# A change to a kernel

A Trainium2 kernel in raw Bass. Each change is traced through the code before it is run; then its result is given, and at the end why.

## The inputs

From the reference program:

~~~python
kernel_name = 'mk_decoder_postln_d1_seqx_r8_0f99c6'
~~~

The reference program's inputs, by name, type and shape:

~~~text
x: float32 [64, 64, 128]
ctx_1024: float32 [64, 64, 128]
L0_attn_W_dtw: float32 [64, 128]
L0_attn_W_dt: float32 [128, 64]
L0_attn_b_dt: float32 [128]
L0_attn_A_log: float32 [128, 16]
L0_attn_W_B: float32 [16, 128]
L0_attn_W_C: float32 [16, 128]
L0_attn_Dp: float32 [128]
L0_attn_ln_g: float32 [128]
L0_attn_ln_b: float32 [128]
L0_attn_W_out: float32 [128, 128]
L0_xattn_igate_kernel: float32 [384, 4]
L0_xattn_igate_bias: float32 [4]
L0_xattn_fgate_kernel: float32 [384, 4]
L0_xattn_fgate_bias: float32 [4]
L0_xattn_outnorm_scale: float32 [128]
L0_ffn_gate_w: float32 [128, 8]
L0_ffn_w1: float32 [8, 128, 512]
L0_ffn_w3: float32 [8, 128, 512]
L0_ffn_w2: float32 [8, 512, 128]
~~~

## The kernel

This version passes the check below. Parts that the changes do not touch are left out, as marked.

~~~python
import concourse.bass as bass
from concourse import mybir
from contextlib import ExitStack
def decoder_layer(nc, x_tok, x_T, ctx_tok, ctx_T, W_dtw_T, W_dt_T, b_dt, A_log, W_BC_T, Dp, ln_g, ln_b, W_out_T,
                  gate_kernel, gate_bias, outnorm, router_w, w1, w3, w2, out):
    f32, bf16, i32 = mybir.dt.float32, mybir.dt.bfloat16, mybir.dt.int32
    ALU, ACT, AX = mybir.AluOpType, mybir.ActivationFunctionType, mybir.AxisListType
    ds = bass.ds
    P = 128
    D, T = x_T.shape
    S = 64
    N = A_log.shape[1]
    R = W_dtw_T.shape[1]
    CH = 512
    NCH = T // CH
    TB = CH // P
    H = 4
    NT = T // P
    BIG = 1.0e30
    ctx = ExitStack()
    with ctx:
        def sb(name, shape, dt=f32):
            return ctx.enter_context(nc.sbuf_tensor(name, shape, dt))
        def pb(name, shape):
            return ctx.enter_context(nc.psum_tensor(name, shape, f32))
        def sem(name):
            return ctx.enter_context(nc.semaphore(name))
# ... lines 28 to 40 left out
        ident = sb("ident", [P, P])
# ... lines 42 to 48 left out
        eps5 = sb("eps5", [P, 1])
        PAD = CH
        xT = sb("xT", [D, T])
        dx = sb("dx", [D, T + PAD])
        decay = sb("decay", [D, T + PAD])
# ... lines 54 to 59 left out
        c_sb = sb("c_sb", [D, 2, CH])
        hc = sb("hc", [D, 2, CH])
# ... lines 62 to 66 left out
        st = sb("st", [P, TB, 6])
        mv = sb("mv", [P, TB, 2])
        lv = sb("lv", [P, TB])
        rstd = sb("rstd", [P, TB])
        st2 = sb("st2", [P, TB, 6])
        mv2 = sb("mv2", [P, TB, 2])
        lv2 = sb("lv2", [P, TB])
# ... lines 74 to 77 left out
        x1_all = sb("x1_all", [P, NCH + 1, TB, D])
        x1T_all = sb("x1T_all", [D, T + PAD])
# ... lines 80 to 107 left out
        sq = sb("sq", [P, TB * H, S // 2])
        flat3 = lambda v: v[:].rearrange("p a b -> p (a b)")
        pabs, pexp, plog, prel = flat3(hv), flat3(cen), flat3(sq), flat3(x1c)
# ... lines 111 to 137 stand in the diff
        pC = pb("pC", [P, 2, CH])
        py = pb("py", [P, CH])
        pq = pb("pq", [P, CH])
        ld_w, ld_x, ld_g = sem("ld_w"), sem("ld_x"), sem("ld_g")
        s_memset, s_const, s_const2 = sem("s_memset"), sem("s_const"), sem("s_const2")
        s_setup_pe, s_proj, s_aexp = sem("s_setup_pe"), sem("s_proj"), sem("s_aexp")
        s_A = sem("s_A")
        s_dtp, s_dts, s_pre, s_bcp = sem("s_dtp"), sem("s_dts"), sem("s_pre"), sem("s_bcp")
        s_abs, s_ex, s_log, s_rel, s_dl, s_dx, s_dec = (sem("s_abs"), sem("s_ex"), sem("s_log"), sem("s_rel"),
                                                        sem("s_dl"), sem("s_dx"), sem("s_dec"))
        s_b1, s_b2, s_b3, s_b4 = sem("s_b1"), sem("s_b2"), sem("s_b3"), sem("s_b4")
        B_ready, C_ready, a_ready, C_copied = sem("B_ready"), sem("C_ready"), sem("a_ready"), sem("C_copied")
        u_done, h_done, hc_done, y_acc = sem("u_done"), sem("h_done"), sem("hc_done"), sem("y_acc")
        y_copied, p_done, p_copied, st_done = sem("y_copied"), sem("p_done"), sem("p_copied"), sem("st_done")
        mv_done, lv_done, rs_done, z_done = sem("mv_done"), sem("lv_done"), sem("rs_done"), sem("z_done")
        xc_done = sem("xc_done")
        st2_done, mv2_done, lv2_done, rs2_done, x1_done = (sem("st2_done"), sem("mv2_done"), sem("lv2_done"),
                                                           sem("rs2_done"), sem("x1_done"))
        x1T_done, x1T_copied, g_done, g_copied = sem("x1T_done"), sem("x1T_copied"), sem("g_done"), sem("g_copied")
        ld_chunk, ld_ctx, x1_kept, x1T_kept = sem("ld_chunk"), sem("ld_ctx"), sem("x1_kept"), sem("x1T_kept")
        s_reset = sem("s_reset")
        s_bc = sem("s_bc")
        s_out = sem("s_out")
# ... lines 161 to 166 stand in the diff
        qk_done, lm1, lm2, D_done, C_done, av_done = (sem("qk_done"), sem("lm1"), sem("lm2"), sem("D_done"),
                                                      sem("C_done"), sem("av_done"))
        n_step, cen_done, sq_done, vsum_done, vlog_done, vrs_done = (sem("n_step"), sem("cen_done"), sem("sq_done"),
                                                                     sem("vsum_done"), sem("vlog_done"), sem("vrs_done"))
        sc_done, zb_done, mvb_done, lvb_done, rsb_done, x2_done = (sem("sc_done"), sem("zb_done"), sem("mvb_done"),
                                                                   sem("lvb_done"), sem("rsb_done"), sem("x2_done"))
# ... lines 173 to 186 stand in the diff
        @block.sync
# ... lines 188 to 193 stand in the diff
                             (gbias[:], gate_bias.broadcast_to([P, 2 * H]))):
                sp.dma_start(dst, src).then_inc(ld_w, 16)
            sp.dma_start(xT[:, :], x_T).then_inc(ld_x, 16)
            sp.dma_start(xbuf[:], x_blocks[:, 0]).then_inc(ld_chunk, 16)
            sp.dma_start(cT_st[:], ctx_T[:, 0:CH]).then_inc(ld_ctx, 16)
            sp.dma_start(onorm[:], outnorm.broadcast_to([P, D])).then_inc(ld_f, 16)
            sp.dma_start(rw[:], router_w).then_inc(ld_f, 16)
            sp.dma_start(w3_sb[:], w3.rearrange("e d f -> d e f")).then_inc(ld_f, 16)
# ... lines 202 to 224 left out
            with sp.Fori(0, NCH) as c:
# ... lines 226 to 228 left out
                sp.dma_start(x1Tc[:], x1T_all[:, ds(c * CH + CH, CH)]).then_inc(b_x1, 16)
                sp.dma_start(cTc[:], ctx_T[:, ds(c * CH, CH)]).then_inc(b_x1, 16)
                for j in range(2):
                    sp.dma_start(hc[:].rearrange("p a (m s) -> p (a m) s", s=S)[64 * j:64 * j + 64],
                                 m_v[j, ds(c, 1)].broadcast_to([64, TB * H, S])
                                 ).then_inc(b_mb, 16)
                for b in range(TB):
                    sp.dma_start(V1[:, H * b:H * b + H, 0:S // 2],
# ... lines 237 to 253 stand in the diff
            nc.gpsimd.memset(sel[:], 0.0).then_inc(s_memset, 1)
            nc.gpsimd.memset(eps5[:], 1e-5).then_inc(s_const, 1)
            pool.wait_ge(s_memset, 2)
            nc.gpsimd.affine_select(out=ident[:], in_=ident[:], compare_op=ALU.not_equal, fill=1.0, base=0,
                                    pattern=[[-1, P]], channel_multiplier=1).then_inc(s_const, 1)
            for part in range(3):
                pool.wait_ge(s_const, 2 + part)
                v = sel[2 * N * part:2 * N * (part + 1), :, :]
                nc.gpsimd.affine_select(out=v, in_=v, compare_op=ALU.not_equal, fill=1.0, base=0,
                                        pattern=[[-1, 2 * N], [0, P]], channel_multiplier=1).then_inc(s_const, 1)
# ... lines 264 to 277 left out
            with pool.Fori(0, NCH) as c:
                for n in range(N):
# ... lines 280 to 282 left out
                    pool.wait_ge(h_done, k + 1 + ONE)
                    pool.wait_ge(C_copied, k + 1)
                    pool.wait_ge(y_acc, k + 1)
                    nc.gpsimd.tensor_tensor(hc[:, n % 2], h[:, n % 2], c_sb[:, n % 2], ALU.mult).then_inc(hc_done, 1)
            residual(NCH)
            pool.wait_ge(hc_done, NCH * N + 2)
            nc.gpsimd.memset(tri[:], 1.0).then_inc(g_const, 1)
# ... lines 290 to 310 stand in the diff
                pool.wait_ge(lm2, c + ONE)
                nc.gpsimd.tensor_tensor(lmask.rearrange("p (m s) -> p m s", s=S), maskT[:].unsqueeze(1).to_broadcast(v16),
                                        mb.rearrange("p (m s) -> p m s", s=S), ALU.subtract).then_inc(lm1, 1)
                pool.wait_ge(cen_done, c + 1)
                nc.gpsimd.tensor_tensor(sq[:], cen[:], cen[:], ALU.mult).then_inc(sq_done, 1)
# ... lines 316 to 321 stand in the diff
            nc.tensor.matmul(pq[:, 0:D], center[:], gw[:], start=True, stop=True)
            nc.tensor.matmul(pq[:, D:2 * D], lnb_rep[:], wout[:], start=True, stop=True).then_inc(s_const2, 1)
            pe.wait_ge(s_proj, 1)
            pe.wait_ge(ld_x, 16)
            with pe.Fori(0, NCH) as c:
                x_c = xT[:, ds(c * CH, CH)]
                pe.wait_ge(s_dts, c + ONE)
                close_wait(pe)
# ... lines 330 to 382 left out
            with pe.Fori(0, NCH) as c:
                for n in range(N):
# ... lines 385 to 393 left out
                    if n == 0:
                        pe.wait_ge(y_copied, c + 1)
                        nc.tensor.matmul(py[:], diag_dp[:], xT[:, ds(c * CH, CH)], start=True, stop=False)
                    nc.tensor.matmul(py[:], ident[:], hc[:, n % 2], start=False, stop=(n == N - 1)).then_inc(y_acc, 1)
# ... lines 398 to 404 stand in the diff
            pe.wait_ge(gate_step, 5)
            nc.tensor.transpose(pC[:, 1, 0:P], mrow[:], ident[:]).then_inc(gate_step, 1)
            pe.wait_ge(E_ready, 1)
            HD = D // H
            with pe.Fori(0, NCH) as c:
                pe.wait_ge(b_x1, 48 * c + 48)
                pe.wait_ge(C_done, c + ONE)
# ... lines 412 to 424 left out
                for b in range(TB):
                    for j in range(2):
                        for hh in range(H):
                            m = b * H + hh
                            last = nc.tensor.matmul(pC[S * j:S * j + S, b // 2, ((b % 2) * H + hh) * (HD + 1):((b % 2) * H + hh + 1) * (HD + 1)],
                                                    Cm[S * j:S * j + S, m * S:m * S + S], V1[S * j:S * j + S, m],
                                                    start=True, stop=True)
                last.then_inc(av_done, 1)
# ... lines 433 to 470 stand in the diff
            act.wait_ge(ld_w, 16 * 11)
            nc.scalar.activation(Aneg[:], alog[:], ACT.Exp).then_inc(s_aexp, 1)
            with act.Fori(0, NCH) as c:
                act.wait_ge(s_dtp, c + 1)
                act.wait_ge(s_pre, c + ONE)
                nc.scalar.copy(dt_sb[:], pa[0:R, 0]).then_inc(s_dts, 1)
                act.wait_ge(s_rel, c + 1 + ONE)
                nc.scalar.activation(pabs, pB[:, 0], ACT.Abs, bias=bdt[:]).then_inc(s_abs, 1)
# ... lines 479 to 534 left out
            act.wait_ge(g_copied, NCH + 1 + ONE)
# ... lines 536 to 539 left out
            nc.scalar.activation(gexp[:], gabs[:], ACT.Exp, scale=-1.0).then_inc(act_step, 1)
            act.wait_ge(act_step, 2)
# ... lines 542 to 547 stand in the diff
                nc.scalar.activation(Dm, lmask, ACT.Exp).then_inc(D_done, 1)
                act.wait_ge(vsum_done, c + 1)
                nc.scalar.activation(vlog[:], vsum[:], ACT.Ln, scale=float(H) / D, bias=eps5[:]).then_inc(vlog_done, 1)
                act.wait_ge(vlog_done, c + 1)
                nc.scalar.activation(vrs[:], vlog[:], ACT.Exp, scale=-0.5).then_inc(vrs_done, 1)
                act.wait_ge(mvb_done, c + 1)
                nc.scalar.activation(lv[:], mv[:, :, 1], ACT.Ln, bias=eps5[:]).then_inc(lvb_done, 1)
# ... lines 555 to 573 stand in the diff
            dve.wait_ge(s_const, 9)
            nc.vector.memset(py[:], 0.0).then_inc(y_acc, 2)
            nc.vector.tensor_scalar(gw[:], wout[:], lng[:], None, ALU.mult)
            nc.vector.tensor_copy(lnb_rep[:], lnb[:].to_broadcast([D, P]))
            nc.vector.tensor_scalar(diag_dp[:], ident[:], dp[:], None, ALU.mult)
            nc.vector.tensor_copy(proj[:, D:2 * D], ident[:])
            nc.vector.tensor_tensor(gkv[:], gk[:, 1], gk[:, 2], ALU.add).then_inc(s_setup_pe, 1)
# ... lines 581 to 685 left out
            nc.vector.tensor_tensor(g_sb[:].rearrange(v3, h=H), gv[:, :, 0:H], pq[:, 0:NG].rearrange(v3, h=H),
                                    ALU.subtract).then_inc(gate_step, 1)
            dve.wait_ge(gate_step, 4)
            nc.vector.tensor_tensor_scan(mrow[:], fence[:], pC[:, 0, 0:P], 0.0, ALU.add, ALU.max).then_inc(gate_step, 1)
# ... lines 690 to 692 left out
            nc.vector.tensor_tensor(nlog[:], cs_sb[:], pC[:, 1, 0:NG], ALU.add).then_inc(gate_step, 1)
            dve.wait_ge(E_ready, 1)
# ... lines 695 to 700 stand in the diff
                lm = lmask.rearrange("p (m s) -> p m s", s=S)
                close_wait(dve)
                nc.vector.tensor_tensor(lm, lm, g_c, ALU.add).then_inc(lm2, 1)
                dve.wait_ge(D_done, c + 1)
                dve.wait_ge(qk_done, c + 1)
                scale = float(HD) ** -0.5
                for hh in range(H):
                    bank = (pa if hh < 2 else pB)[:, hh % 2, 0:TB * S].rearrange("p (b s) -> p b s", s=S)
# ... lines 709 to 744 left out
                for b in range(TB):
                    last = nc.vector.bn_stats(st[:, b], z[:, b])
                last.then_inc(stb_done, 1)
                dve.wait_ge(stb_done, c + 1)
                close_wait(dve)
                for b in range(TB):
                    last = nc.vector.bn_aggr(mv[:, b], st[:, b])
# ... lines 752 to 836 stand in the diff
    ("ctx_tok", lambda i: i["ctx_1024"].reshape(4096, 128)),
    ("ctx_T", lambda i: i["ctx_1024"].reshape(4096, 128).T),
    ("W_dtw_T", lambda i: i["L0_attn_W_dtw"].T),
    ("W_dt_T", lambda i: i["L0_attn_W_dt"].T),
# ... lines 841 to 875 left out
~~~

## The check

Each version is built for the chip and then run in the instruction-level simulator with its race detector on. The run must end, and the outputs must be finite and agree with the reference within bounds. A version can fail by a data race, a semaphore race, a deadlock, NaN or inf, wrong values, a read of memory that it has not written, or a refusal by the build. The simulator fills memory that was never written with NaN and refuses most reads of bytes that still belong to an earlier tile.

## Change 1, to the kernel above

~~~diff
--- before.py
+++ after.py
@@ -111,27 +111,67 @@
         delta = x1Tc[:]
         E, F = w1.shape[0], w1.shape[2]
         FB = F // P
-        x2_st = sb("x2_st", [P, TB, D])
+        K2 = 2
+        REG = T + P
+        NTIL = K2 * T // P + E
+        NTAB = NTIL + 1
+        SPARE = NTAB - K2 * T // P
+        ROW = D + 2
+        x2r = sb("x2r", [P, K2, TB, ROW])
         x2T_st = sb("x2T_st", [D, CH])
         rw = sb("rw", [D, E])
-        logits = sb("logits", [P, NCH, TB, E])
         w1_sb = decay[:, 0:E * F].rearrange("p (e f) -> p e f", e=E)
         w3_sb = sb("w3_sb", [D, E, F])
         w2_sb = x1T_all[:, 0:E * F].rearrange("p (e f d) -> p e f d", e=E, f=FB)
         rank = sb("rank", [P, E])
-        top = sb("top", [P, 2, NT])
-        tie = sb("tie", [P, NT, E])
-        tmax = sb("tmax", [P, NT])
-        hot = sb("hot", [P, 2, NT, E])
-        rest = sb("rest", [P, NT, E])
-        share = sb("share", [P, 2, NT])
-        wi = sb("wi", [P, NCH, TB, E])
+        lgc = sb("lgc", [P, TB, E])
+        top = sb("top", [P, K2, TB])
+        tie = sb("tie", [P, TB, E])
+        tmax = sb("tmax", [P, TB])
+        hot = sb("hot", [P, K2, TB, E])
+        rest = sb("rest", [P, TB, E])
+        mask = sb("mask", [P, TB, E], bf16)
+        tri_s = sb("tri_s", [P, P], bf16)
+        ones = sb("ones", [P, P], bf16)
+        share = sb("share", [P, 3, TB])
+        pos = sb("pos", [P, TB, E])
+        carry = sb("carry", [P, E])
+        hp = sb("hp", [P, K2 * TB, E])
+        posf = sb("posf", [P, K2 * TB])
+        idx = sb("idx", [P, K2 * TB], i32)
+        destf = sb("destf", [P, K2, TB])
+        regbase = sb("regbase", [P, E])
+        cnt = sb("cnt", [P, E])
+        kstep = sb("kstep", [P, E, T // P])
+        kcmp = sb("kcmp", [P, E, T // P])
+        ntl = sb("ntl", [P, E])
+        cum = sb("cum", [P, E])
+        onesf = sb("onesf", [P, E])
+        skip = sb("skip", [P, E])
+        zif = sb("zif", [P, E])
+        zidx = sb("zidx", [P, E], i32)
+        pcol = sb("pcol", [P, 1])
+        zrow = sb("zrow", [P, E + SPARE, ROW])
+        tix = sb("tix", [P, NTAB])
+        tge, tw = (v[:].rearrange("p a c -> p (a c)")[:, 0:NTAB * E].rearrange("p (n e) -> p n e", e=E) for v in (u, c_sb))
+        tsum = sb("tsum", [P, 2, NTAB])
+        eoff = sb("eoff", [P, NTAB], i32)
+        rowt = sb("rowt", [P, NTAB], i32)
+        ffn = x1_all[:].rearrange("p c b d -> p (c b d)")
+        xin = ffn[:, 0:4 * D].rearrange("p (a d) -> p a d", a=4)
+        xgT = ffn[:, 512:1024].rearrange("p (a d) -> p a d", a=4)
+        hs = ffn[:, 1024:2048].rearrange("p (a f) -> p a f", a=2)
+        hT = ffn[:, 2048:3072].rearrange("p (a f) -> p a f", a=2)
+        yt = ffn[:, 3072:3584].rearrange("p (a d) -> p a d", a=4)
         sil = u
-        hT = x1_all[:].rearrange("p c b d -> p (c b d)")[:, 0:2 * FB * CH].rearrange("p (a f c) -> p a f c", a=2, f=FB)
-        acc = sb("acc", [P, TB, D])
-        zf = sb("zf", [P, TB, D])
+        meta = sb("meta", [P, 4, 2])
+        y0b, y1b, zf = h, c_sb, hc
         x2_all = xT
-        x2T_all = dx
+        w1_flat = decay[:, 0:E * F]
+        w3_flat = w3_sb[:].rearrange("p e f -> p (e f)")
+        w2_flat = x1T_all[:, 0:E * F]
+        xg_dram = nc.dram_tensor("xg_dram", (E * REG + SPARE * P, ROW), f32, kind="Internal").ap()
+        y2_dram = nc.dram_tensor("y2_dram", (K2 * T + (E + SPARE) * P, D), f32, kind="Internal").ap()
         m_dram = nc.dram_tensor("m_dram", (NG, P), f32, kind="Internal").ap()
         pa = pb("pa", [P, 2, CH])
         pB = pb("pB", [P, 2, CH])
@@ -161,6 +201,16 @@
         x_blocks = x_tok.rearrange("(c b p) d -> p c b d", p=P, b=TB)
         out_blocks = out.rearrange("(c b p) d -> p c b d", p=P, b=TB)
         passed, act_step, b_free, hv_done, stb_done = sem("passed"), sem("act_step"), sem("b_free"), sem("hv_done"), sem("stb_done")
+        sc_sem, r_step, r_exp, mask_done, rk_done, x2r_done, idx_done = (sem("sc_sem"), sem("r_step"), sem("r_exp"),
+                                                                         sem("mask_done"), sem("rk_done"),
+                                                                         sem("x2r_done"), sem("idx_done"))
+        t_step, tab_done, zero_out, x_in, m_in, xT_tr, xT_cp = (sem("t_step"), sem("tab_done"), sem("zero_out"),
+                                                                [sem(f"x_in{r}") for r in range(4)], [sem(f"m_in{r}") for r in range(4)], sem("xT_tr"), sem("xT_cp"))
+        up_done, sil_done, mul_done, hT_tr, hT_cp, dn_done, y_cp, y_out = (
+            sem("up_done"), sem("sil_done"), sem("mul_done"), sem("hT_tr"), sem("hT_cp"), sem("dn_done"), sem("y_cp"),
+            [sem(f"y_out{r}") for r in range(4)])
+        y_in, zsum, fst, fmv, frs, fz, spread_rdy = ([sem(f"y_in{r}") for r in range(2)], sem("zsum"), sem("fst"), sem("fmv"), sem("frs"),
+                                                     sem("fz"), sem("spread_rdy"))
         gate_step, g_const, m_ready, m_stored, E_ready = (sem("gate_step"), sem("g_const"), sem("m_ready"),
                                                           sem("m_stored"), sem("E_ready"))
         b_x1, b_x1T, b_cT, b_v, b_mb = sem("b_x1"), sem("b_x1T"), sem("b_cT"), sem("b_v"), sem("b_mb")
@@ -173,14 +223,10 @@
         x2T_done, x2T_copied, lg_done, lg_copied, x2_kept, x2T_kept = (sem("x2T_done"), sem("x2T_copied"),
                                                                        sem("lg_done"), sem("lg_copied"),
                                                                        sem("x2_kept"), sem("x2T_kept"))
-        ld_f, r_step, r_exp, wi_ready = sem("ld_f"), sem("r_step"), sem("r_exp"), sem("wi_ready")
-        h_up, sil_done, hT_done, dn_done, acc_done = (sem("h_up"), sem("sil_done"), sem("hT_done"), sem("dn_done"),
-                                                      sem("acc_done"))
-        f_step, f_mv, f_lv, f_rs, f_z, f_out = (sem("f_step"), sem("f_mv"), sem("f_lv"), sem("f_rs"), sem("f_z"),
-                                                sem("f_out"))
+        ld_f = sem("ld_f")
         ONE = 1
-        primed = (s_dts, s_b2, s_abs, s_rel, s_pre, s_dl, z_done, g_copied, p_done, x1T_kept, x1_kept, x1T_done, h_done,
-                  b_free, lm2, C_done, hv_done, lg_copied, x2_kept, x2T_kept, hT_done, acc_done, s_out)
+        primed = (hT_cp, s_dts, s_b2, s_abs, s_rel, s_pre, s_dl, z_done, g_copied, p_done, x1T_kept, x1_kept, x1T_done, h_done,
+                  b_free, lm2, C_done, hv_done, lg_copied, x2_kept, r_exp)
         def close_wait(engine):
             engine.sem_inc(passed, 1)
         block = ctx.enter_context(nc.Block())
@@ -188,6 +234,10 @@
         def _(sp):
             for started in primed:
                 sp.sem_inc(started, ONE)
+            sp.sem_inc(mul_done, 2)
+            sp.sem_inc(dn_done, 1)
+            sp.sem_inc(y_cp, 2)
+            sp.sem_inc(xT_tr, 4)
             for dst, src in ((wdtw[:], W_dtw_T), (wdt[:], W_dt_T), (bdt[:], b_dt), (alog[:], A_log),
                              (wbc[:], W_BC_T), (dp[:], Dp), (lng[:], ln_g), (lnb[:], ln_b), (wout[:], W_out_T),
                              (gk[:], gate_kernel.rearrange("(s p) g -> p s g", p=P)),
@@ -237,17 +287,58 @@
                                  c_blocks[:, ds(c, 1), b].rearrange("p c (h e) -> p (c h) e", h=H)).then_inc(b_v, 16)
                 sp.wait_ge(x2_done, c + 1)
                 close_wait(sp)
-                sp.dma_start(x2_all[:, ds(c * CH, CH)], x2_st[:].rearrange("p b d -> p (b d)")).then_inc(x2_kept, 16)
-                sp.wait_ge(x2T_copied, c + 1)
-                close_wait(sp)
-                sp.dma_start(x2T_all[:, ds(c * CH, CH)], x2T_st[:]).then_inc(x2T_kept, 16)
+                sp.dma_start(x2_all[:, ds(c * CH, CH)].rearrange("p (b d) -> p b d", b=TB),
+                             x2r[:, 0, :, 0:D]).then_inc(x2_kept, 16)
             sp.wait_ge(b_free, NCH + ONE)
             sp.dma_start(w2_sb, w2.rearrange("e (b p) d -> p e b d", p=P)).then_inc(ld_f, 16)
-            with sp.Fori(0, NCH) as c:
-                sp.wait_ge(f_z, c + 1)
+            sp.wait_ge(tab_done, 1)
+            sp.dma_start(xg_dram[E * REG:, :].rearrange("(n p) r -> p n r", p=P),
+                         zrow[:, E:]).then_inc(zero_out, 16)
+            sp.wait_ge(zero_out, 16)
+            sp.wait_ge(sc_sem, 128 * NCH + 16 * E + 16)
+            sp.wait_ge(x2_kept, 16 * NCH + ONE)
+            def load_x(q, slot):
+                i = 4 * q + slot
+                sp.wait_ge(xT_tr, i - 3 + 4)
                 close_wait(sp)
-                sp.dma_start(out_blocks[:, ds(c, 1)].rearrange("p c b d -> p (c b) d"), zf[:]).then_inc(s_out, 16)
-            sp.wait_ge(s_out, 16 * NCH + ONE)
+                row = sp.value_load(rowt[0:1, ds(i, 1)], min_val=0, max_val=E * REG + (SPARE - 1) * P)
+                sp.dma_start(xin[:, slot % 4], xg_dram[ds(row, P), 0:D]).then_inc(x_in[slot % 4], 16)
+            def load_meta(q, slot):
+                i = 4 * q + slot
+                sp.wait_ge(y_out[slot % 4], 16 * (q + slot // 4 + 1))
+                close_wait(sp)
+                row = sp.value_load(rowt[0:1, ds(i, 1)], min_val=0, max_val=E * REG + (SPARE - 1) * P)
+                sp.dma_start(meta[:, slot % 4], xg_dram[ds(row, P), D:ROW]).then_inc(m_in[slot % 4], 16)
+            sp.wait_ge(tab_done, 2)
+            load_x(0, 0)
+            with sp.Fori(0, NTIL // 4) as it:
+                for r in range(4):
+                    i = it * 4 + r
+                    load_x(it, r + 1)
+                    load_meta(it, r)
+            for r in range(4):
+                sp.wait_ge(y_out[r], 16 * (NTIL // 4 + 1))
+            y_blocks = y2_dram[0:K2 * T].rearrange("(k c b p) d -> k p c b d", k=K2, p=P, b=TB)
+            v4 = "p (b d) -> p b d"
+            def fetch(c, slot):
+                sp.dma_start(y0b[:, slot].rearrange(v4, b=TB), y_blocks[0][:, ds(c, 1)].rearrange("p c b d -> p (c b) d")
+                             ).then_inc(y_in[slot], 16)
+                sp.dma_start(y1b[:, slot].rearrange(v4, b=TB), y_blocks[1][:, ds(c, 1)].rearrange("p c b d -> p (c b) d")
+                             ).then_inc(y_in[slot], 16)
+            def store(c, slot):
+                sp.wait_ge(fz, c + 1)
+                close_wait(sp)
+                sp.dma_start(out_blocks[:, ds(c, 1)].rearrange("p c b d -> p (c b) d"),
+                             zf[:, slot].rearrange(v4, b=TB)).then_inc(s_out, 16)
+            fetch(0, 0)
+            fetch(1, 1)
+            with sp.Fori(0, NCH // 2 - 1) as it:
+                for r in range(2):
+                    store(it * 2 + r, r)
+                    fetch(it * 2 + r + 2, r)
+            store(NCH - 2, 0)
+            store(NCH - 1, 1)
+            sp.wait_ge(s_out, 16 * NCH)
         @block.gpsimd
         def _(pool):
             nc.gpsimd.memset(ident[:], 0.0).then_inc(s_memset, 1)
@@ -290,21 +381,44 @@
             nc.gpsimd.memset(fence[:], 0.0).then_inc(g_const, 1)
             nc.gpsimd.memset(maskT[:], 0.0).then_inc(g_const, 1)
             nc.gpsimd.memset(V1[:, :, S // 2:], 1.0).then_inc(g_const, 1)
-            nc.gpsimd.memset(acc[:], 0.0).then_inc(g_const, 1)
-            pool.wait_ge(g_const, 5)
+            nc.gpsimd.memset(zrow[:, :, 0:D], 0.0).then_inc(g_const, 1)
+            nc.gpsimd.memset(zrow[:, :, D + 1:], 0.0).then_inc(g_const, 1)
+            nc.gpsimd.memset(ones[:], 1.0).then_inc(g_const, 1)
+            nc.gpsimd.memset(onesf[:], 1.0).then_inc(g_const, 1)
+            nc.gpsimd.memset(tri_s[:], 1.0).then_inc(g_const, 1)
+            pool.wait_ge(g_const, 9)
             nc.gpsimd.memset(fence[:, 0:P:S], -BIG).then_inc(g_const, 1)
-            for e in range(E):
-                nc.gpsimd.memset(rank[:, e:e + 1], float(E - e)).then_inc(g_const, 1)
+            imprecise = dict(allow_small_or_imprecise_dtypes=True)
+            nc.gpsimd.iota(rank[:], pattern=[[-1, E]], base=E, channel_multiplier=0, **imprecise).then_inc(g_const, 1)
+            nc.gpsimd.iota(regbase[:], pattern=[[REG, E]], base=0, channel_multiplier=0, **imprecise).then_inc(g_const, 1)
+            nc.gpsimd.iota(carry[:], pattern=[[REG, E]], base=0, channel_multiplier=0, **imprecise).then_inc(g_const, 1)
+            nc.gpsimd.iota(destf[:], pattern=[[T, K2], [P, TB]], base=0, channel_multiplier=1,
+                           **imprecise).then_inc(g_const, 1)
+            nc.gpsimd.iota(kstep[:], pattern=[[0, E], [P, T // P]], base=0, channel_multiplier=0,
+                           **imprecise).then_inc(g_const, 1)
+            nc.gpsimd.iota(tix[:], pattern=[[1, NTAB]], base=0, channel_multiplier=0, **imprecise).then_inc(g_const, 1)
+            nc.gpsimd.iota(pcol[:], pattern=[[0, 1]], base=0, channel_multiplier=1, **imprecise).then_inc(g_const, 1)
+            nc.gpsimd.iota(zrow[:, :, D].bitcast(i32), pattern=[[P, E + SPARE]], base=K2 * T,
+                           channel_multiplier=1).then_inc(g_const, 1)
+            nc.gpsimd.affine_select(out=tri_s[:], in_=tri_s[:], compare_op=ALU.is_gt, fill=0.0, base=0,
+                                    pattern=[[1, P]], channel_multiplier=-1).then_inc(g_const, 1)
             nc.gpsimd.affine_select(out=tri[:], in_=tri[:], compare_op=ALU.is_ge, fill=0.0, base=0,
                                     pattern=[[1, P]], channel_multiplier=-1).then_inc(g_const, 1)
-            pool.wait_ge(g_const, 7 + E)
+            pool.wait_ge(g_const, 20)
             nc.gpsimd.memset(tri[0:S, S:P], 0.0).then_inc(g_const, 1)
-            pool.wait_ge(g_const, 8 + E)
+            pool.wait_ge(g_const, 21)
             for j in range(2):
                 nc.gpsimd.affine_select(out=maskT[S * j:S * j + S], in_=maskT[S * j:S * j + S], compare_op=ALU.is_ge,
                                         fill=-BIG, base=0, pattern=[[1, S]],
                                         channel_multiplier=-1).then_inc(g_const, 1)
-                pool.wait_ge(g_const, 9 + E + j)
+                pool.wait_ge(g_const, 22 + j)
+            nothing = bass.IndirectOffsetOnAxis(ap=zrow[:, 0, D:D + 1].bitcast(i32), axis=0)
+            nc.gpsimd.indirect_dma_start(out=xg_dram, out_offset=nothing, in_=zrow[:, 0], in_offset=None).then_inc(sc_sem, 16)
+            for ahead in range(4):
+                nc.gpsimd.indirect_dma_start(out=y2_dram, out_offset=nothing, in_=zrow[:, 0, 0:D],
+                                             in_offset=None).then_inc(y_out[ahead], 16)
+                pool.wait_ge(y_out[ahead], 16)
+            pool.wait_ge(sc_sem, 16)
             v16 = [P, TB * H, S]
             with pool.Fori(0, NCH) as c:
                 pool.wait_ge(b_mb, 32 * c + 32)
@@ -316,6 +430,31 @@
                 pool.wait_ge(sc_done, 2 * c + 1)
                 nc.gpsimd.tensor_tensor(z[:], hv[:].rearrange("p (b h) e -> p b (h e)", b=TB), x1c[:],
                                         ALU.add).then_inc(zb_done, 1)
+                pool.wait_ge(x2r_done, 2 * c + 2)
+                pool.wait_ge(idx_done, c + 1)
+                close_wait(pool)
+                for k in range(K2):
+                    for b in range(TB):
+                        m = k * TB + b
+                        nc.gpsimd.indirect_dma_start(
+                            out=xg_dram, out_offset=bass.IndirectOffsetOnAxis(ap=idx[:, m:m + 1], axis=0),
+                            in_=x2r[:, k, b], in_offset=None).then_inc(sc_sem, 16)
+            pool.wait_ge(tab_done, 1)
+            for e in range(E):
+                nc.gpsimd.indirect_dma_start(
+                    out=xg_dram, out_offset=bass.IndirectOffsetOnAxis(ap=zidx[:, e:e + 1], axis=0),
+                    in_=zrow[:, e], in_offset=None).then_inc(sc_sem, 16)
+            def scatter(q, slot):
+                i = 4 * q + slot
+                pool.wait_ge(y_cp, i + 1 + 2)
+                pool.wait_ge(m_in[slot % 4], 16 * (q + slot // 4 + 1))
+                close_wait(pool)
+                nc.gpsimd.indirect_dma_start(
+                    out=y2_dram, out_offset=bass.IndirectOffsetOnAxis(ap=meta[:, slot % 4, 0:1].bitcast(i32), axis=0),
+                    in_=yt[:, slot % 4], in_offset=None).then_inc(y_out[slot % 4], 16)
+            with pool.Fori(0, NTIL // 4) as it:
+                for r in range(4):
+                    scatter(it, r)
         @block.tensor
         def _(pe):
             pe.wait_ge(s_setup_pe, 1)
@@ -398,7 +537,7 @@
             for n in range(N):
                 tail(NCH, n)
             pe.wait_ge(gate_step, 1)
-            pe.wait_ge(g_const, 10 + E)
+            pe.wait_ge(g_const, 23)
             nc.tensor.matmul(pq[:, 0:NG], tri[:], lfg[:], start=True, stop=True).then_inc(gate_step, 1)
             pe.wait_ge(gate_step, 3)
             nc.tensor.transpose(pC[:, 0, 0:P], g_sb[:], ident[:]).then_inc(gate_step, 1)
@@ -433,38 +572,82 @@
                 pe.wait_ge(x2_done, c + 1)
                 pe.wait_ge(lg_copied, c + ONE)
                 for b in range(TB):
-                    last = nc.tensor.transpose(pq[:, b * P:(b + 1) * P], x2_st[:, b], ident[:])
+                    last = nc.tensor.transpose(pq[:, b * P:(b + 1) * P], x2r[:, 0, b, 0:D], ident[:])
                 last.then_inc(x2T_done, 1)
                 pe.wait_ge(x2T_copied, c + 1)
                 for b in range(TB):
                     last = nc.tensor.matmul(py[:, b * E:(b + 1) * E], x2T_st[:, b * P:(b + 1) * P], rw[:], start=True,
                                             stop=True)
                 last.then_inc(lg_done, 1)
-            pe.wait_ge(x2T_kept, 16 * NCH + ONE)
-            pe.wait_ge(ld_f, 80)
-            pe.wait_ge(r_step, 100)
-            NU = E * FB
-            with pe.Fori(0, NCH) as c:
-                x_c = x2T_all[:, ds(c * CH, CH)]
-                def down(e):
-                    pe.wait_ge(hT_done, c * NU + (e + 1) * FB)
-                    pe.wait_ge(acc_done, c * E + e - 1 + ONE + 1)
-                    for b in range(TB):
-                        for f in range(FB):
-                            last = nc.tensor.matmul((pC, pC)[0][:, e % 2, b * D:(b + 1) * D], hT[:, e % 2, f, b * P:(b + 1) * P],
-                                                    w2_sb[:, e, f], start=(f == 0), stop=(f == FB - 1))
-                    last.then_inc(dn_done, 1)
-                for e in range(E):
-                    for f in range(FB):
-                        i = e * FB + f
-                        pe.wait_ge(hT_done, c * NU + i - 1 + ONE + 1)
-                        close_wait(pe)
-                        nc.tensor.matmul(pa[:, i % 2], w1_sb[:, e, f * P:(f + 1) * P], x_c, start=True, stop=True)
-                        nc.tensor.matmul(pB[:, i % 2], w3_sb[:, e, f * P:(f + 1) * P], x_c, start=True,
-                                         stop=True).then_inc(h_up, 1)
-                    if e > 0:
-                        down(e - 1)
-                down(E - 1)
+                pe.wait_ge(mask_done, c + 1)
+                pe.wait_ge(x2T_copied, c + 1)
+                nc.tensor.matmul(pq[:, 0:TB * E], tri_s[:], mask[:].rearrange("p b e -> p (b e)"), start=True, stop=False)
+                for b in range(TB):
+                    left = TB - 1 - b
+                    if left:
+                        nc.tensor.matmul(pq[:, (b + 1) * E:TB * E].rearrange("p (b e) -> p b e", e=E), ones[:],
+                                         mask[:, b].unsqueeze(1).to_broadcast([P, left, E]), start=False, stop=left == 1)
+                for b in range(TB):
+                    last = nc.tensor.matmul(py[:, TB * E:(TB + 1) * E], ones[:], mask[:, b], start=(b == 0),
+                                            stop=(b == TB - 1))
+                last.then_inc(rk_done, 1)
+            pe.wait_ge(ld_f, 64)
+            pe.wait_ge(tab_done, 2)
+            tiles = dict(min_val=0, max_val=(E - 1) * F)
+            def up(q, slot):
+                i = 4 * q + slot
+                pe.wait_ge(xT_cp, i + 1)
+                pe.wait_ge(mul_done, i - 1 + 2)
+                close_wait(pe)
+                eo = pe.value_load(eoff[0:1, ds(i, 1)], **tiles)
+                lhs = xgT[:, slot % 4]
+                nc.tensor.matmul(pa[:, slot % 2], lhs, w1_flat[:, ds(eo, F)], start=True, stop=True)
+                nc.tensor.matmul(pB[:, slot % 2], lhs, w3_flat[:, ds(eo, F)], start=True, stop=True).then_inc(up_done, 1)
+            def turn_h(q, slot):
+                i = 4 * q + slot
+                pe.wait_ge(mul_done, i + 1 + 2)
+                pe.wait_ge(hT_cp, i + ONE)
+                for f in range(FB):
+                    last = nc.tensor.transpose(pC[:, 0, f * P:(f + 1) * P], hs[:, slot % 2, f * P:(f + 1) * P], ident[:])
+                last.then_inc(hT_tr, 1)
+            def down(q, slot):
+                i = 4 * q + slot
+                pe.wait_ge(hT_cp, i + 1 + ONE)
+                pe.wait_ge(y_cp, i - 1 + 2)
+                close_wait(pe)
+                eo = pe.value_load(eoff[0:1, ds(i, 1)], **tiles)
+                o = (pC[:, 1] if slot % 2 else py[:])[:, 0:D]
+                for f in range(FB):
+                    last = nc.tensor.matmul(o, hT[:, slot % 2, f * P:(f + 1) * P], w2_flat[:, ds(eo + f * D, D)],
+                                            start=(f == 0), stop=(f == FB - 1))
+                last.then_inc(dn_done, 1)
+            def turn_x(q, slot):
+                i = 4 * q + slot
+                pe.wait_ge(x_in[slot % 4], 16 * (q + slot // 4 + 1))
+                pe.wait_ge(xT_cp, i)
+                nc.tensor.transpose(pq[:, 0:P], xin[:, slot % 4], ident[:]).then_inc(xT_tr, 1)
+            pe.wait_ge(x_in[0], 16)
+            nc.tensor.transpose(pq[:, 0:P], xin[:, 0], ident[:]).then_inc(xT_tr, 1)
+            turn_x(0, 1)
+            up(0, 0)
+            up(0, 1)
+            turn_h(0, 0)
+            turn_x(0, 2)
+            with pe.Fori(0, (NTIL - 4) // 4) as it:
+                for r in range(4):
+                    i = it * 4 + 1 + r
+                    up(it, r + 2)
+                    turn_h(it, r + 1)
+                    down(it, r)
+                    turn_x(it, r + 3)
+            for i in range(NTIL - 3, NTIL):
+                if i + 1 < NTIL:
+                    up(0, i + 1)
+                turn_h(0, i)
+                down(0, i - 1)
+                if i + 2 < NTIL:
+                    turn_x(0, i + 2)
+            down(0, NTIL - 1)
         @block.scalar
         def _(act):
             nc.scalar.preload_act_table_set("natural_log_exp_and_others")
@@ -542,6 +725,7 @@
             nc.scalar.activation(glog[:], gexp[:], ACT.Ln, bias=1.0).then_inc(act_step, 1)
             act.wait_ge(gate_step, 7)
             nc.scalar.activation(floor_[:], nlog[:], ACT.Exp, scale=-1.0).then_inc(E_ready, 1)
+            NR, RS = 26, 13
             with act.Fori(0, NCH) as c:
                 act.wait_ge(lm2, c + 1 + ONE)
                 act.wait_ge(C_done, c + ONE)
@@ -555,19 +739,47 @@
                 act.wait_ge(lvb_done, c + 1)
                 nc.scalar.activation(rstd[:], lv[:], ACT.Exp, scale=-0.5).then_inc(rsb_done, 1)
                 act.wait_ge(x2T_done, c + 1)
-                act.wait_ge(x2T_kept, 16 * c + ONE)
                 nc.scalar.copy(x2T_st[:], pq[:]).then_inc(x2T_copied, 1)
-            act.wait_ge(r_step, 50)
-            nc.scalar.activation(share[:, 1], share[:, 0], ACT.Exp).then_inc(r_exp, 1)
+                nc.scalar.copy(x2r[:, 1, :, 0:D], x2r[:, 0, :, 0:D]).then_inc(x2r_done, 1)
+                act.wait_ge(r_step, NR * c + RS)
+                nc.scalar.activation(share[:, 1], share[:, 0], ACT.Exp).then_inc(r_exp, 1)
+            def gate_act(q, slot):
+                i = 4 * q + slot
+                act.wait_ge(up_done, i + 1)
+                act.wait_ge(mul_done, i - 1 + 2)
+                nc.scalar.activation(sil[:, slot % 2], pa[:, slot % 2], ACT.Silu).then_inc(sil_done, 1)
+            def copy_hT(q, slot):
+                i = 4 * q + slot
+                act.wait_ge(hT_tr, i + 1)
+                act.wait_ge(dn_done, i - 1 + 1)
+                nc.scalar.copy(hT[:, slot % 2], pC[:, 0]).then_inc(hT_cp, 1)
+            def weigh(q, slot):
+                i = 4 * q + slot
+                act.wait_ge(dn_done, i + 1 + 1)
+                act.wait_ge(m_in[slot % 4], 16 * (q + slot // 4 + 1))
+                act.wait_ge(y_out[slot % 4], 16 * (q + slot // 4 + 1))
+                o = (pC[:, 1] if slot % 2 else py[:])[:, 0:D]
+                nc.scalar.activation(yt[:, slot % 4], o, ACT.Copy, scale=meta[:, slot % 4, 1:2]).then_inc(y_cp, 1)
+            gate_act(0, 0)
+            gate_act(0, 1)
+            copy_hT(0, 0)
+            with act.Fori(0, (NTIL - 4) // 4) as it:
+                for r in range(4):
+                    i = it * 4 + 1 + r
+                    gate_act(it, r + 2)
+                    copy_hT(it, r + 1)
+                    weigh(it, r)
+            for i in range(NTIL - 3, NTIL):
+                if i + 1 < NTIL:
+                    gate_act(0, i + 1)
+                copy_hT(0, i)
+                weigh(0, i - 1)
+            weigh(0, NTIL - 1)
             with act.Fori(0, NCH) as c:
-                for e in range(E):
-                    for f in range(FB):
-                        i = e * FB + f
-                        act.wait_ge(h_up, c * E * FB + i + 1)
-                        act.wait_ge(hT_done, c * E * FB + i - 1 + ONE + 1)
-                        nc.scalar.activation(sil[:, i % 2], pa[:, i % 2], ACT.Silu).then_inc(sil_done, 1)
-                act.wait_ge(f_mv, c + 1)
-                nc.scalar.activation(lv2[:], lv[:], ACT.Sqrt).then_inc(f_rs, 1)
+                act.wait_ge(fmv, c + 1)
+                nc.scalar.activation(lv[:], mv[:, :, 1], ACT.Ln, bias=eps5[:]).then_inc(frs, 1)
+                act.wait_ge(frs, 2 * c + 1)
+                nc.scalar.activation(rstd[:], lv[:], ACT.Exp, scale=-0.5).then_inc(frs, 1)
         @block.vector
         def _(dve):
             dve.wait_ge(ld_w, 16 * 11)
@@ -695,6 +907,7 @@
             HD = D // H
             M = TB * H
             NSTEP = 6
+            NR, RS = 26, 13
             with dve.Fori(0, NCH) as c:
                 dve.wait_ge(lm1, c + 1)
                 g_c = g_sb[:, ds(c * M, M)].unsqueeze(2).to_broadcast([P, M, S])
@@ -752,85 +965,123 @@
                 last.then_inc(mvb_done, 1)
                 dve.wait_ge(rsb_done, c + 1)
                 dve.wait_ge(x2_kept, 16 * c + ONE)
-                for b in range(TB):
-                    last = nc.vector.tensor_scalar(x2_st[:, b], z[:, b], mv[:, b, 0:1], rstd[:, b:b + 1],
+                dve.wait_ge(sc_sem, 128 * c + 16)
+                for b in range(TB):
+                    last = nc.vector.tensor_scalar(x2r[:, 0, b, 0:D], z[:, b], mv[:, b, 0:1], rstd[:, b:b + 1],
                                                    ALU.subtract, ALU.mult)
                 last.then_inc(x2_done, 1)
                 dve.wait_ge(lg_done, c + 1)
+                step = [0]
+                def link(ins, n_inc=1):
+                    step[0] += 1
+                    ins.then_inc(r_step, 1)
+                    dve.wait_ge(r_step, NR * c + step[0])
+                wide = [P, TB, E]
+                link(nc.vector.tensor_copy(lgc[:], py[:, 0:TB * E].rearrange("p (b e) -> p b e", e=E)))
+                src = lgc[:]
+                for k in range(K2):
+                    link(nc.vector.tensor_reduce(top[:, k], src, AX.X, ALU.max))
+                    link(nc.vector.tensor_tensor(tie[:], src, top[:, k].unsqueeze(2).to_broadcast(wide), ALU.is_equal))
+                    link(nc.vector.tensor_tensor(tie[:], tie[:], rank[:].unsqueeze(1).to_broadcast(wide), ALU.mult))
+                    link(nc.vector.tensor_reduce(tmax[:], tie[:], AX.X, ALU.max))
+                    link(nc.vector.tensor_tensor(hot[:, k], tie[:], tmax[:].unsqueeze(2).to_broadcast(wide), ALU.is_equal))
+                    if k == 0:
+                        link(nc.vector.scalar_tensor_tensor(rest[:], hot[:, 0], -BIG, lgc[:], ALU.mult, ALU.add))
+                        src = rest[:]
+                link(nc.vector.tensor_tensor(share[:, 0], top[:, 1], top[:, 0], ALU.subtract))
+                assert step[0] == RS
+                nc.vector.tensor_tensor(mask[:], hot[:, 0], hot[:, 1], ALU.add).then_inc(mask_done, 1)
+                link(nc.vector.tensor_copy(x2r[:, :, :, D].bitcast(i32), destf[:]))
+                link(nc.vector.tensor_scalar(destf[:], destf[:], float(CH), None, ALU.add))
+                dve.wait_ge(r_exp, c + 1 + ONE)
+                link(nc.vector.tensor_scalar(share[:, 0], share[:, 1], 1.0, None, ALU.add))
+                link(nc.vector.reciprocal(share[:, 2], share[:, 0]))
+                link(nc.vector.tensor_copy(x2r[:, 0, :, D + 1], share[:, 2]))
+                link(nc.vector.tensor_tensor(x2r[:, 1, :, D + 1], share[:, 1], share[:, 2], ALU.mult))
+                dve.sem_inc(x2r_done, 1)
+                dve.wait_ge(rk_done, c + 1)
+                link(nc.vector.tensor_tensor(pos[:], pq[:, 0:TB * E].rearrange("p (b e) -> p b e", e=E),
+                                             carry[:].unsqueeze(1).to_broadcast(wide), ALU.add))
+                link(nc.vector.tensor_tensor(carry[:], carry[:], py[:, TB * E:(TB + 1) * E], ALU.add))
+                for k in range(K2):
+                    link(nc.vector.tensor_tensor(hp[:, k * TB:(k + 1) * TB], hot[:, k], pos[:], ALU.mult))
+                link(nc.vector.tensor_reduce(posf[:], hp[:], AX.X, ALU.add))
+                nc.vector.tensor_copy(idx[:], posf[:]).then_inc(idx_done, 1)
+                dve.sem_inc(lg_copied, 1)
+                dve.sem_inc(b_free, 1)
+                dve.sem_inc(r_step, NR - step[0])
+            steps = [0]
+            def tlink(ins):
+                steps[0] += 1
+                ins.then_inc(t_step, 1)
+                dve.wait_ge(t_step, steps[0])
+            dve.wait_ge(idx_done, NCH)
+            tlink(nc.vector.tensor_scalar(zif[:], carry[:], pcol[:], None, ALU.add))
+            tlink(nc.vector.tensor_copy(zidx[:], zif[:]))
+            dve.sem_inc(tab_done, 1)
+            tlink(nc.vector.tensor_tensor(cnt[:], carry[:], regbase[:], ALU.subtract))
+            tlink(nc.vector.tensor_tensor(kcmp[:], cnt[:].unsqueeze(2).to_broadcast([P, E, T // P]), kstep[:], ALU.is_gt))
+            tlink(nc.vector.tensor_reduce(ntl[:], kcmp[:], AX.X, ALU.add))
+            tlink(nc.vector.tensor_tensor_scan(cum[:], onesf[:], ntl[:], 0.0, ALU.mult, ALU.add))
+            tlink(nc.vector.tensor_scalar(skip[:], ntl[:], -float(P), float(REG), ALU.mult, ALU.add))
+            tshape = [P, NTAB, E]
+            tlink(nc.vector.tensor_tensor(tge, tix[:].unsqueeze(2).to_broadcast(tshape),
+                                          cum[:].unsqueeze(1).to_broadcast(tshape), ALU.is_ge))
+            tlink(nc.vector.tensor_tensor(tw, tge, skip[:].unsqueeze(1).to_broadcast(tshape), ALU.mult))
+            tlink(nc.vector.tensor_reduce(tsum[:, 0], tge, AX.X, ALU.add))
+            tlink(nc.vector.tensor_reduce(tsum[:, 1], tw, AX.X, ALU.add))
+            tlink(nc.vector.tensor_scalar(tsum[:, 0], tsum[:, 0], float(E - 1), float(F), ALU.min, ALU.mult))
+            tlink(nc.vector.scalar_tensor_tensor(tsum[:, 1], tix[:], float(P), tsum[:, 1], ALU.mult, ALU.add))
+            tlink(nc.vector.tensor_copy(eoff[:], tsum[:, 0]))
+            tlink(nc.vector.tensor_copy(rowt[:], tsum[:, 1]))
+            dve.sem_inc(tab_done, 1)
+            def product_h(q, slot):
+                i = 4 * q + slot
+                dve.wait_ge(sil_done, i + 1)
+                nc.vector.tensor_tensor(hs[:, slot % 2], sil[:, slot % 2], pB[:, slot % 2], ALU.mult).then_inc(mul_done, 1)
+            def copy_xT(q, slot):
+                i = 4 * q + slot
+                dve.wait_ge(xT_tr, i + 1 + 4)
+                nc.vector.tensor_copy(xgT[:, slot % 4], pq[:, 0:P]).then_inc(xT_cp, 1)
+            copy_xT(0, 0)
+            copy_xT(0, 1)
+            product_h(0, 0)
+            product_h(0, 1)
+            copy_xT(0, 2)
+            with dve.Fori(0, (NTIL - 4) // 4) as it:
+                for r in range(4):
+                    i = it * 4 + 1 + r
+                    product_h(it, r + 2)
+                    copy_xT(it, r + 3)
+            for i in range(NTIL - 3, NTIL):
+                if i + 1 < NTIL:
+                    product_h(0, i + 1)
+                if i + 2 < NTIL:
+                    copy_xT(0, i + 2)
+            def finish(it, slot):
+                c = 2 * it + slot
+                dve.wait_ge(y_in[slot], 32 * (it + 1))
                 close_wait(dve)
-                nc.vector.tensor_copy(logits[:, ds(c, 1)].rearrange("p c b e -> p (c b e)"), py[:, 0:TB * E]
-                                      ).then_inc(lg_copied, 1)
-                dve.wait_ge(lg_copied, c + 1 + ONE)
-                dve.sem_inc(b_free, 1)
-            step = [0]
-            def link(ins):
-                step[0] += 1
-                ins.then_inc(r_step, 1)
-                dve.wait_ge(r_step, step[0])
-            wide = [P, NT, E]
-            lg = logits[:].rearrange("p c b e -> p (c b) e")
-            dve.wait_ge(lg_copied, NCH + ONE)
-            src = lg
-            for i in range(2):
-                link(nc.vector.tensor_reduce(top[:, i], src, AX.X, ALU.max))
-                link(nc.vector.tensor_tensor(tie[:], src, top[:, i].unsqueeze(2).to_broadcast(wide), ALU.is_equal))
-                link(nc.vector.tensor_tensor(tie[:], tie[:], rank[:].unsqueeze(1).to_broadcast(wide), ALU.mult))
-                link(nc.vector.tensor_reduce(tmax[:], tie[:], AX.X, ALU.max))
-                link(nc.vector.tensor_tensor(hot[:, i], tie[:], tmax[:].unsqueeze(2).to_broadcast(wide), ALU.is_equal))
-                if i == 0:
-                    link(nc.vector.scalar_tensor_tensor(rest[:], hot[:, 0], -BIG, lg, ALU.mult, ALU.add))
-                    src = rest[:]
-            link(nc.vector.tensor_tensor(share[:, 0], top[:, 1], top[:, 0], ALU.subtract))
-            ready = 50 - step[0]
-            dve.sem_inc(r_step, ready)
-            dve.wait_ge(r_exp, 1)
-            step[0] = 50
-            link(nc.vector.tensor_scalar(tmax[:], share[:, 1], 1.0, None, ALU.add))
-            link(nc.vector.reciprocal(share[:, 0], tmax[:]))
-            link(nc.vector.tensor_tensor(share[:, 1], share[:, 1], share[:, 0], ALU.mult))
-            for i in range(2):
-                link(nc.vector.tensor_tensor(hot[:, i], hot[:, i], share[:, i].unsqueeze(2).to_broadcast(wide), ALU.mult))
-            link(nc.vector.tensor_tensor(wi[:].rearrange("p c b e -> p (c b) e"), hot[:, 0], hot[:, 1], ALU.add))
-            dve.sem_inc(r_step, 100 - step[0])
-            with dve.Fori(0, NCH) as c:
-                def gather(e):
-                    dve.wait_ge(dn_done, c * E + e + 1)
-                    dve.wait_ge(acc_done, c * E + e + ONE)
-                    close_wait(dve)
-                    for b in range(TB):
-                        src = x2_all[:, ds(c * CH + b * D, D)] if e == 0 else acc[:, b]
-                        last = nc.vector.scalar_tensor_tensor(acc[:, b], pC[:, e % 2, b * D:(b + 1) * D],
-                                                              wi[:, ds(c, 1), b, e:e + 1].rearrange("p c e -> p (c e)"), src, ALU.mult, ALU.add)
-                    last.then_inc(acc_done, 1)
-                for e in range(E):
-                    for f in range(FB):
-                        i = e * FB + f
-                        dve.wait_ge(sil_done, c * E * FB + i + 1)
-                        if e >= 2 or True:
-                            dve.wait_ge(dn_done, c * E + e - 1) if e >= 1 else None
-                        nc.vector.tensor_tensor(hT[:, e % 2, f], sil[:, i % 2], pB[:, i % 2], ALU.mult).then_inc(hT_done, 1)
-                    if e > 0:
-                        gather(e - 1)
-                gather(E - 1)
-                dve.wait_ge(acc_done, c * E + E + ONE)
-                for b in range(TB):
-                    last = nc.vector.bn_stats(st[:, b], acc[:, b])
-                last.then_inc(f_step, 1)
-                dve.wait_ge(f_step, 3 * c + 1)
+                nc.vector.tensor_tensor(y0b[:, slot], y0b[:, slot], x2_all[:, ds(c * CH, CH)], ALU.add).then_inc(zsum, 1)
+                dve.wait_ge(zsum, 2 * c + 1)
+                nc.vector.tensor_tensor(y0b[:, slot], y0b[:, slot], y1b[:, slot], ALU.add).then_inc(zsum, 1)
+                dve.wait_ge(zsum, 2 * c + 2)
+                for b in range(TB):
+                    last = nc.vector.bn_stats(st[:, b], y0b[:, slot, b * D:(b + 1) * D])
+                last.then_inc(fst, 1)
+                dve.wait_ge(fst, c + 1)
                 close_wait(dve)
                 for b in range(TB):
                     last = nc.vector.bn_aggr(mv[:, b], st[:, b])
-                last.then_inc(f_step, 1)
-                dve.wait_ge(f_step, 3 * c + 2)
-                nc.vector.tensor_scalar(lv[:], mv[:, :, 1], 1e-5, None, ALU.add).then_inc(f_mv, 1)
-                dve.wait_ge(f_rs, c + 1)
-                nc.vector.reciprocal(rstd[:], lv2[:]).then_inc(f_step, 1)
-                dve.wait_ge(f_step, 3 * c + 3)
-                dve.wait_ge(s_out, 16 * c + ONE)
-                for b in range(TB):
-                    last = nc.vector.tensor_scalar(zf[:, b], acc[:, b], mv[:, b, 0:1], rstd[:, b:b + 1],
-                                                   ALU.subtract, ALU.mult)
-                last.then_inc(f_z, 1)
+                last.then_inc(fmv, 1)
+                dve.wait_ge(frs, 2 * c + 2)
+                for b in range(TB):
+                    last = nc.vector.tensor_scalar(zf[:, slot, b * D:(b + 1) * D], y0b[:, slot, b * D:(b + 1) * D],
+                                                   mv[:, b, 0:1], rstd[:, b:b + 1], ALU.subtract, ALU.mult)
+                last.then_inc(fz, 1)
+            with dve.Fori(0, NCH // 2) as it:
+                for r in range(2):
+                    finish(it, r)
 _LAYOUT = [
     ("x_tok", lambda i: i["x"].reshape(4096, 128)),
     ("x_T", lambda i: i["x"].reshape(4096, 128).T),
~~~

### Trace

1. Hunks in order.
 - Buffers: `x2r`, `zrow`, tables, `xg_dram`, `y2_dram`; `ffn` views of `x1_all`; `y0b, y1b, zf = h, c_sb, hc`; w1/w2/w3 flat views.
 - Semaphores: per-slot `x_in`, `m_in`, `y_out`, `y_in`; `primed` loses `s_out`, `x2T_kept`, `hT_done`, `acc_done` and gains `hT_cp`, `r_exp`.
 - SP: extra primes, loads of gathered tiles and meta, fetch and store pairs.
 - Pool: iotas, masks, indirect scatters.
 - PE: rank matmuls on `pq`/`py`, sparse FFN on `pa`, `pB`, `pC`, `pq`, `py`; `wait_ge(ld_f, 80)` becomes 64.
 - ACT: exp per chunk, Silu, copies, weighing.
 - DVE: routing per chunk, tables, products, final norm.

2. Sizes. T=4096, NCH=8, TB=4. `pa[:, slot % 2]` takes F columns of a 512-wide bank and `hs` splits 1024 columns in two, so F=512 and FB=4. With E*F at most 4608, take E=8 for the counts: NTIL=72, NTAB=73, SPARE=9, REG=4224, ROW=130. Views of `ffn` end at 3584 of 4608 columns. `tge` needs 584 of 1024 columns. The whole SBUF sum cannot be formed from the printed lines.

3. Does `g_const` add up? Tri, fence, maskT, V1 give 4; five more memsets give 9, matching `wait_ge(g_const, 9)`. Fence stripe 10, eight iotas 18, two selects 20, tri corner 21, two maskT selects 23. PE waits 23, and DVE reaches the constants through `gate_step`. The counts agree.

4. Routing. Links run: `lgc` 1, first k to 7, second k to 12, share 13; the assert and ACT's `NR * c + RS` agree. Then 14, 15, 16 to 19, pos 20, carry 21, hp 22 and 23, posf 24, `sem_inc` 2 makes 26. `x2r_done` gets one from ACT and one from DVE; ACT's next one needs the next `x2_done`, which comes after DVE's, so `2 * c + 2` means both.

5. Rank matmuls. `tri_s` keeps j > p, so the product counts earlier tokens. `start=True` goes to the whole 32 columns of `pq`, the others add; `py[:, 32:40]` has its own group, and the logits in `py` were copied by link 1 before `mask_done`. DVE reads both after `rk_done`; PE's next overwrite waits `lg_copied`. No bank is shared in time.

6. Can `x2r` be overwritten with a scatter in flight? Chunk 0 waits `sc_sem` 16 (the warm-up); chunk 1 waits 144, all eight scatters. The last total is 16+1024+128=1168, as SP waits. Destinations are disjoint: tokens below `carry`, padding from `carry`, spare tiles from `E * REG`.

7. Tables. Tile i past the total gets row `E*REG + (i-total)*128`; with i=72 and total 64 this is 8*128 past, the `max_val`. `eoff` is clamped at 7*512. In bounds.

8. FFN pipeline. SP loads tiles 0 to 72; `load_x` of tile 4 waits `xT_tr` 5 with 4 primed, so transpose 0 is done. PE loop trips j=0..67: `up(j+2)`, `turn_h(j+1)`, `down(j)`, `turn_x(j+3)`; the tail finishes 68 to 71. `up(j+2)` waits `mul_done` j+3, hence product j, the last user of that `pa`/`pB` bank. `down(j)` waits `y_cp` j+1, hence weigh j-2. `copy_hT(i)` waits `dn_done` i, hence down i-2. No cycle appears: `load_meta(i)` needs scatter i-4, which needs tiles only up to i-2, already issued.

9. Who orders the weight loads before PE's reads? Increments of `ld_f` that show: onorm, rw, w3, and w2 (`sp.dma_start(w2_sb, ...).then_inc(ld_f, 16)`); the w1 load stands in left-out, untouched lines. The version before waited 80 and passed, so at least 80 is delivered, five loads. The diff removes none. Now `pe.wait_ge(ld_f, 64)` is met by four of five. The w2 load is issued last, after `b_free` reaches NCH+ONE; the other four can supply 64 alone.

10. Does another wait cover w2? `down(0, 0)` reads `w2_flat`, the same bytes of `x1T_all`. PE's other waits are `tab_done` (DVE), `x_in` (later SP loads), `xT_cp`, `mul_done`, `hT_cp`, `y_cp`. SP itself never waits on `ld_f` after issuing w2. One chain is that `x_in` loads go out on SP's queue after w2. The Trainium skill's DMA page says completion is not FIFO per issuing engine, and that an earlier descriptor in a queue is guaranteed to have finished reading but not writing. The write of `w2_sb` is therefore unordered with the matmul read. An unseen wait inside the chunk loop could not cover it either, since w2 starts only after the last chunk frees.

11. Is it also a semaphore race? If w1 is still unobserved, w1 or w2 could fill the fourth 16. That turns on left-out lines, while w2's missing order does not.

12. The final phase. `finish(c)` writes `zf[:, slot]`; `store(c)` reads it by DMA into `out_blocks` and increments `s_out`. The old wait on `s_out` before `zf` is gone. For c=2, DVE waits `y_in[0]` 64, from `fetch(2, 0)`, issued right after `store(0, 0)` without waiting for it. Only queue order separates the store's read from the rewrite. Per queue and SDMA engine an earlier descriptor's read is done when a later one completes, and both transfers span 128 partitions, so hardware may keep this safe; there is still no semaphore edge. This is a second, weaker suspicion.

13. `y0b` and `y1b` refills wait `fz` of the older chunk, so DVE has read them. `rstd` and `mv` are fenced by `frs` and `fmv`.

14. Ranking. Counts, shapes and bounds hold. The first fault met is the matmul on w2 after a wait of 64 out of 80; the rewritten `zf` buffer comes later. Both are unordered accesses to the same memory, so the forecast is a data race. Doubt remains in case same-queue loads are treated as ordered.

Verdict before the run: it fails with a data race (chance of passing: 27 in 100).

### Result

The version passed the check.

## Why change 1 passed

A near version failed with a data race:

~~~text
RaceCondition: Single-core race (core 0)
WRITE(y2_dram) without proper synchronization with prior op WRITE(y2_dram) that updates y_out3 to 288, but this WRITE only waited on y_out3 >= 272. Both are SDMA packets (numbered per (queue, engine) ring, over the whole run, in the order their producers registered them): prior is packet #144 on SWDGE queue 0 (qPoolDynamic) engine 4; current is packet #145 on SWDGE queue 0 (qPoolDynamic) engine 0: different SDMA engines of one queue, and nothing but a waited semaphore orders packets across engines. Remedy: wait the earlier DMA's semaphore before issuing the later one, or keep every packet of o [cut]
[cut]
~~~

From that version to this one (the hunks that bear on the fault; 3 others are left out):

~~~diff
--- before.py
+++ after.py
@@ -152,8 +152,7 @@
         zidx = sb("zidx", [P, E], i32)
         pcol = sb("pcol", [P, 1])
-        zrow = sb("zrow", [P, ROW])
+        zrow = sb("zrow", [P, E + SPARE, ROW])
         tix = sb("tix", [P, NTAB])
-        tge = sb("tge", [P, NTAB, E])
-        tw = sb("tw", [P, NTAB, E])
+        tge, tw = (v[:].rearrange("p a c -> p (a c)")[:, 0:NTAB * E].rearrange("p (n e) -> p n e", e=E) for v in (u, c_sb))
         tsum = sb("tsum", [P, 2, NTAB])
         eoff = sb("eoff", [P, NTAB], i32)
@@ -173,5 +172,5 @@
         w2_flat = x1T_all[:, 0:E * F]
         xg_dram = nc.dram_tensor("xg_dram", (E * REG + SPARE * P, ROW), f32, kind="Internal").ap()
-        y2_dram = nc.dram_tensor("y2_dram", (K2 * T + P, D), f32, kind="Internal").ap()
+        y2_dram = nc.dram_tensor("y2_dram", (K2 * T + (E + SPARE) * P, D), f32, kind="Internal").ap()
         m_dram = nc.dram_tensor("m_dram", (NG, P), f32, kind="Internal").ap()
         pa = pb("pa", [P, 2, CH])
@@ -295,5 +294,5 @@
             sp.wait_ge(tab_done, 1)
             sp.dma_start(xg_dram[E * REG:, :].rearrange("(n p) r -> p n r", p=P),
-                         zrow[:].unsqueeze(1).to_broadcast([P, SPARE, ROW])).then_inc(zero_out, 16)
+                         zrow[:, E:]).then_inc(zero_out, 16)
             sp.wait_ge(zero_out, 16)
             sp.wait_ge(sc_sem, 128 * NCH + 16 * E + 16)
@@ -400,5 +399,5 @@
             nc.gpsimd.iota(tix[:], pattern=[[1, NTAB]], base=0, channel_multiplier=0, **imprecise).then_inc(g_const, 1)
             nc.gpsimd.iota(pcol[:], pattern=[[0, 1]], base=0, channel_multiplier=1, **imprecise).then_inc(g_const, 1)
-            nc.gpsimd.iota(zrow[:, D:D + 1].bitcast(i32), pattern=[[0, 1]], base=K2 * T,
+            nc.gpsimd.iota(zrow[:, :, D].bitcast(i32), pattern=[[P, E + SPARE]], base=K2 * T,
                            channel_multiplier=1).then_inc(g_const, 1)
             nc.gpsimd.affine_select(out=tri_s[:], in_=tri_s[:], compare_op=ALU.is_gt, fill=0.0, base=0,
@@ -445,5 +444,5 @@
                 nc.gpsimd.indirect_dma_start(
                     out=xg_dram, out_offset=bass.IndirectOffsetOnAxis(ap=zidx[:, e:e + 1], axis=0),
-                    in_=zrow[:], in_offset=None).then_inc(sc_sem, 16)
+                    in_=zrow[:, e], in_offset=None).then_inc(sc_sem, 16)
             def scatter(q, slot):
                 i = 4 * q + slot
~~~

The place most likely to break is the `y2_dram` scatter. `scatter` waits only on `y_cp` and its own slot's `m_in`; through `load_meta` and `weigh` that reaches the previous `y_out` of the same slot, so up to four neighbouring scatters are unordered. They must write different rows.

Token rows do, since `destf` numbers them by k and token. Filler rows did not in the near version: one `zrow` with `pattern=[[0, 1]], base=K2 * T` gave every padding tail and spare tile the same 128 targets. The message fits: `y_out3` reaches 288 = 16·18 at scatter q=16, tile 67, while the later write had seen only 272, from q=15. It is likely one of the next few scatters, also carrying filler rows.

Now `pattern=[[P, E + SPARE]]` gives each filler block its own 128 rows, `zrow[:, e]` and `zrow[:, E:]` send them out, and `y2_dram` has `(E + SPARE) * P` extra rows. An expert's padding falls in at most one processed tile. The warm-up writes to block 0 are each waited by `pool.wait_ge(y_out[ahead], 16)`.

The deciding rule stands in the message: only a waited semaphore orders packets across engines. The DMA page agrees that nothing orders DMAs across the 16 engines.

On a chip. No chip run of this version is shown, and a pass in the simulator leaves that open.

The trace in hindsight. Step 10's conclusion, that the write of `w2_sb` is unordered with the matmul read, is false. The step cites non-FIFO completion but omits the same page's rule that a semaphore increment is a strongly ordered write, landing after every earlier write from that SDMA engine. The w2 load, the `zero_out` store and the `x_in` loads all follow on SP's queue with 128 partitions outermost, so each uses 16 engines. `sp.wait_ge(zero_out, 16)` precedes `load_x`, and PE waits for a full `x_in`; w2 has landed by then. Step 11's closing clause about w2's missing order and step 14's forecast of a race on w2 rest on that conclusion and are false with it. The step's statement that SP never waits on `ld_f` is true but beside the point.

Step 12's `zf` reuse is in the passing version. Its own read-completion argument, with `fetch` behind `store` and 16 engines on both, closes it; step 14 should not have carried it on as a fault.

No step checked the rows written to `y2_dram`: step 6 proved disjointness for `xg_dram` only. The `zrow` iota and the per-slot `y_out` waits show that real risk and its closure.

To carry over. When scatters in flight are fenced only per slot, check that the padding and spare rows, not just the real ones, have distinct destinations. Before calling an unwaited load unordered, see whether a later waited DMA on the same queue uses all the same SDMA engines.
